# A change to a kernel

A Trainium2 kernel in raw Bass. Each change is traced through the code before it is run; then its result is given, and at the end why.

## The inputs

From the reference program:

~~~python
kernel_name = 'mk_sandwich_d1_jaxref_r8_ff4c01'
_drawn_inputs = setup_inputs
def setup_inputs(seed: int=0):
    np.random.seed(seed)
    _w = jnp.asarray
    def _L0_attn_setup():
        import jax, jax.numpy as jnp
        import numpy as np
        B, S, EMB = (2, 256, 512)
        NHEADS, KVHEADS, HEAD_D = (32, 8, 128)
        SPLITS = (NHEADS * HEAD_D, KVHEADS * HEAD_D, KVHEADS * HEAD_D)
        key = jax.random.key(seed)
        k1, k2, k3 = jax.random.split(key, 3)
        q = jax.random.normal(k1, (B, S, EMB), dtype=jnp.float32)
        w_qkv = jax.random.normal(k2, (sum(SPLITS), EMB), dtype=jnp.float32) * 0.02
        w_dense = jax.random.normal(k3, (EMB, NHEADS * HEAD_D), dtype=jnp.float32) * 0.02
        return {'q': q, 'w_qkv': w_qkv, 'w_dense': w_dense}
    _L0_attn_in = _L0_attn_setup()
    def _L0_ffn_setup():
        import jax, jax.numpy as jnp
        import numpy as np
        BS = 128
        FP8_MAX = 448.0
        def act_quant(x):
            T, K = x.shape
            xb = x.reshape(T, K // BS, BS)
            amax = jnp.max(jnp.abs(xb), axis=-1)
            scale = amax / FP8_MAX + 1e-12
            xq = (xb / scale[:, :, None]).reshape(T, K)
            return (xq, scale)
        def linear_dsv3(x, wq, w_scale):
            T, K = x.shape
            N = wq.shape[0]
            xq, xs = act_quant(x)
            xdq = (xq.reshape(T, K // BS, BS) * xs[:, :, None]).reshape(T, K)
            wdq = (wq.reshape(N // BS, BS, K // BS, BS) * w_scale[:, None, :, None]).reshape(N, K)
            return xdq @ wdq.T
        key = jax.random.key(seed)
        ks = jax.random.split(key, 4)
        DIM, INTER = (512, 1792)
        def make_qweight(k, n, m):
            w = jax.random.normal(k, (n, m), dtype=jnp.float32) * 0.02
            wb = w.reshape(n // BS, BS, m // BS, BS)
            amax = jnp.max(jnp.abs(wb), axis=(1, 3))
            scale = amax / FP8_MAX + 1e-12
            wq = (wb / scale[:, None, :, None]).reshape(n, m)
            return (wq, scale)
        x = jax.random.normal(ks[0], (2, 128, DIM), dtype=jnp.float32)
        w1, w1_scale = make_qweight(ks[1], INTER, DIM)
        w3, w3_scale = make_qweight(ks[2], INTER, DIM)
        w2, w2_scale = make_qweight(ks[3], DIM, INTER)
        return {'x': x, 'w1': w1, 'w1_scale': w1_scale, 'w3': w3, 'w3_scale': w3_scale, 'w2': w2, 'w2_scale': w2_scale}
    _L0_ffn_in = _L0_ffn_setup()
    _d = {'L0_attn_q': _L0_attn_in['q'], 'L0_attn_w_qkv': _L0_attn_in['w_qkv'], 'L0_attn_w_dense': _L0_attn_in['w_dense'], 'L0_ffn_w1': _L0_ffn_in['w1'], 'L0_ffn_w1_scale': _L0_ffn_in['w1_scale'], 'L0_ffn_w3': _L0_ffn_in['w3'], 'L0_ffn_w3_scale': _L0_ffn_in['w3_scale'], 'L0_ffn_w2': _L0_ffn_in['w2'], 'L0_ffn_w2_scale': _L0_ffn_in['w2_scale']}
    _x0 = _d['L0_attn_q']
    _d['L0_attn_q'] = jax.random.normal(jax.random.fold_in(jax.random.key(seed), 1), (1, 1024, 512), dtype=_x0.dtype)
    del _x0
    return _d
def setup_inputs(seed=0):
    import zlib
    import numpy as np
    out = dict(_drawn_inputs(seed))
    spreads = {}
    factors = {}
    for name, (base, spread) in spreads.items():
        noise = np.random.default_rng([zlib.crc32(name.encode()), seed]).standard_normal(out[name].shape)
        drawn = base * np.exp(spread * noise) if base else spread * noise
        out[name] = jnp.asarray(drawn.astype(out[name].dtype))
    for name, factor in factors.items():
        out[name] = (out[name] * factor).astype(out[name].dtype)
    return out
~~~

## The kernel

This version passes the check below. Parts that the changes do not touch are left out, as marked.

~~~python
from contextlib import ExitStack
import concourse.bass as bass
from concourse import mybir
F32 = mybir.dt.float32
F32R = mybir.dt.float32r
ALU = mybir.AluOpType
ACT = mybir.ActivationFunctionType
AXX = mybir.AxisListType.X
P = 128
BANK = 512
NEG = -1.0e38
EPS = 1e-5
FP8_MAX = 448.0
SCALE_FLOOR = 1e-12
def sandwich_kernel(nc, x, w_attn, w_dense, w_up, w_down, s_up, s_down, out):
    S, D = x.shape
    G = w_attn.shape[0]
    KT = D // P
    WC = w_attn.shape[3]
    HG = WC // P - 2
    NT = S // P
    NH = S // BANK
    C = w_up.shape[0]
    CW = w_up.shape[3] // 2
    CB = CW // P
    SCALE = float(P) ** -0.5
    K_COL, V_COL = HG * P, (HG + 1) * P
# ... lines 28 to 53 stand in the diff
        def sem(name):
            return ctx.enter_context(nc.semaphore(name))
        xnT_hi = sb("xnT_hi", [P, KT, S], F32R)
        xnT_lo_at = nc.sbuf_base
        xnT = [xnT_hi, sb("xnT_lo", [P, KT, S], F32R)]
        w = [sb(f"w_{p}", [P, KT, WC], F32R) for p in ("hi", "lo")]
        qT = [sb(f"qT_{p}", [P, HG, S], F32R) for p in ("hi", "lo")]
        kT = [sb(f"kT_{p}", [P, S], F32R) for p in ("hi", "lo")]
        v = [sb(f"v_{p}", [P, NT, P], F32R) for p in ("hi", "lo")]
        wd = [sb(f"wd_{p}", [P, HG, D], F32R) for p in ("hi", "lo")]
        pT = [sb(f"pT_{p}", [P, NT, BANK], F32R) for p in ("hi", "lo")]
        oT = [sb(f"oT_{p}", [P, BANK], F32R) for p in ("hi", "lo")]
        probs = sb("probs", [P, HG, S])
        vt = sb("vt", [P, BANK])
        xt = probs[:].rearrange("p h (u d) -> p (h u) d", d=D)
# ... lines 69 to 71 left out
        ident = sb("ident", [P, P])
# ... lines 73 to 75 left out
        lsum = sb("lsum", [P, HG])
        rsum = sb("rsum", [P, HG])
        st = sb("st", [P, NT, 6])
        mv = sb("mv", [P, NT, 2])
        mv1 = sb("mv1", [P, NT, 2])
        rstd = sb("rstd", [P, NT])
        rstd1 = sb("rstd1", [P, NT])
        half = sb("half", [P, 1])
# ... lines 84 to 90 left out
        xn1T = [xnT_hi[:], pT[1][:].rearrange("p j c -> p (j c)").rearrange("p (k s) -> p k s", k=KT)]
# ... lines 92 to 94 left out
        raw_w = raw[:].rearrange("p (k c) -> p k c", k=KT)
        raw_wd = raw[:, 0:HG * D].rearrange("p (h d) -> p h d", h=HG)
        UPC = KT * 2 * CW
        raw_up = raw[:, 0:UPC].rearrange("p (k c) -> p k c", k=KT)
        raw_down = raw[:, UPC:UPC + CB * D].rearrange("p (k d) -> p k d", k=CB)
        psS = ctx.enter_context(nc.psum_tensor("psS", [P, 2, S], F32))
        psT = ctx.enter_context(nc.psum_tensor("psT", [P, 2, BANK], F32))
        psOY = ctx.enter_context(nc.psum_tensor("psOY", [P, 2, BANK], F32))
# ... lines 103 to 108 stand in the diff
        out_done = sem("out_done")
        raw_free = sem("raw_free")
        const_ready = sem("const_ready")
# ... lines 112 to 114 left out
        w_ready = sem("w_ready")
        wd_ready = sem("wd_ready")
        stat_x, stat_y, stat_x1, stat_fin = (sem(f"stat_{n}") for n in ("x", "y", "x1", "fin"))
        rstd_x, rstd_y, rstd_x1, rstd_fin = (sem(f"rstd_{n}") for n in ("x", "y", "x1", "fin"))
        own_step = sem("own_step")
        xn_ready = sem("xn_ready")
        xn1_ready = sem("xn1_ready")
        t_full = sem("t_full")
        t_hi = sem("t_hi")
        t_done = sem("t_done")
        s_full = sem("s_full")
        s_done = sem("s_done")
        e_done = sem("e_done")
        r_done = sem("r_done")
        p_ready = sem("p_ready")
        o_full = sem("o_full")
        o_hi = sem("o_hi")
        o_done = sem("o_done")
        y_full = sem("y_full")
# ... lines 134 to 147 left out
        d_done = sem("d_done")
        z_ready = sem("z_ready")
        fin_ready = sem("fin_ready")
# ... lines 151 to 170 stand in the diff
            sp.dma_start(raw_wd, w_dense[0]).then_inc(wd_in, 16)
            with sp.Fori(0, G - 1) as g:
                sp.wait_ge(raw_free, 2 * g + 2)
                sp.dma_start(raw_w, w_attn[g + 1]).then_inc(w_in, 16)
                sp.wait_ge(raw_free, 2 * g + 3)
                sp.dma_start(raw_wd, w_dense[g + 1]).then_inc(wd_in, 16)
            sp.wait_ge(raw_free, 2 * G)
            sp.dma_start(raw_up, w_up[0]).then_inc(ffn_in, 16)
            sp.dma_start(raw_down, w_down[0]).then_inc(ffn_in, 16)
            sp.wait_ge(t_full, T_LAST)
# ... lines 181 to 191 left out
        def _(pool):
            STEP_GROUP = KT + HG
            STEP_FFN = G * STEP_GROUP
            PIECES = KT + CB
            def inverse_root(rs, means, i, stat, done):
                pool.wait_ge(stat, i + 1)
                nc.gpsimd.tensor_tensor(rs[:, i:i + 1], means[:, i, 1:2], half[:], ALU.pow).then_inc(done, 1)
            def split(parts, source, step, done):
                wait_apart()
                nc.gpsimd.tensor_scalar(parts[0], source, 1.0, 1.0, ALU.mult, ALU.mult).then_inc(pool_step, 1)
                pool.wait_ge(pool_step, step)
# ... lines 203 to 210 stand in the diff
                                        ALU.mult, ALU.mult).then_inc(p_ready, 1)
            def split_projections(g, k):
                split([t[:, k, :] for t in w], raw_w[:, k, :], g * STEP_GROUP + k + 1, w_ready)
                if k == KT - 1:
                    pool.wait_ge(w_ready, g * KT + KT)
                    pool.sem_inc(raw_free, 1)
            def split_dense(g):
                pool.wait_ge(wd_in, 16 * g + 16)
                for h in range(HG):
                    split([t[:, h, :] for t in wd], raw_wd[:, h, :], g * STEP_GROUP + KT + h + 1, wd_ready)
                pool.wait_ge(wd_ready, g * HG + HG)
                pool.sem_inc(raw_free, 1)
            def prepare(c, slot, k):
                if k < KT:
                    source, parts = raw_up[:, k, :], [t[:, k, 0:2 * CW] for t in (w, qT)[slot]]
                    table, at, n, done = s_up_b, c * (KT * 2 * CB) + k * 2 * CB, 2 * CB, up_ready
                else:
                    source, parts = raw_down[:, k - KT, :], [t[:, slot * CB + k - KT, :] for t in wd]
                    table, at, n, done = s_down_b, c * (CB * D // P) + (k - KT) * (D // P), D // P, down_ready
                blocks = source.rearrange("p (n c) -> p n c", c=P)
                scales = table[:, bass.ds(at, n)].unsqueeze(2).broadcast_to([P, n, P])
                step = STEP_FFN + c * (2 * PIECES) + 2 * k
                nc.gpsimd.tensor_tensor(blocks, blocks, scales, ALU.mult).then_inc(pool_step, 1)
                pool.wait_ge(pool_step, step + 1)
                split(parts, source, step + 2, done)
                if k == PIECES - 1:
                    pool.wait_ge(up_ready, c * KT + KT)
                    pool.wait_ge(down_ready, c * CB + CB)
                    pool.sem_inc(raw_free, 1)
# ... lines 240 to 268 left out
            nc.gpsimd.memset(half[:], -0.5).then_inc(const_ready, 1)
            nc.gpsimd.memset(ident[:], 0.0).then_inc(const_ready, 1)
            nc.gpsimd.memset(mask[:], 0.0).then_inc(const_ready, 1)
            pool.wait_ge(const_ready, 3)
            nc.gpsimd.affine_select(out=ident[:], in_=ident[:], compare_op=ALU.not_equal, fill=1.0, base=0,
                                    pattern=[[-1, P]], channel_multiplier=1).then_inc(const_ready, 1)
            nc.gpsimd.affine_select(out=mask[:, S - P:S], in_=mask[:, S - P:S], compare_op=ALU.is_ge, fill=NEG,
                                    base=0, pattern=[[-1, P]], channel_multiplier=1).then_inc(const_ready, 1)
            nc.gpsimd.memset(y[:], 0.0).then_inc(const_ready, 1)
# ... lines 278 to 332 stand in the diff
                        pool.wait_ge(ffn_in, 64)
                    if n <= PIECES:
                        prepare(1, 1, n - 1)
# ... lines 336 to 339 left out
            feed_forward_chunk(C - 1, 0, False)
            for s in range(NT - 2, NT + 1):
# ... lines 342 to 399 stand in the diff
                    hi_of_hidden(n - 2, n % 2)
            with act.Fori(0, (C - 1) // 2) as r:
# ... lines 402 to 407 left out
        def _(dve):
            own = [0]
            def link(instruction):
                own[0] += 1
                instruction.then_inc(own_step, 1)
# ... lines 413 to 490 stand in the diff
            def residual(s):
                i = ORDER[s]
                dve.wait_ge(rstd_y, s + 1)
                link(normalise(y[:, i, :], y[:, i, :], mv, rstd, s))
                dve.wait_ge(x_in[i], 32)
                link(nc.vector.tensor_tensor(x1[:, i, :], x1[:, i, :], y[:, i, :], ALU.add))
                statistics(x1[:, i, :], s, mv1, stat_x1)
            def scaled_norm(s):
                i, slot = ORDER[s], s % 2
                dve.wait_ge(rstd_x1, s + 1)
                link(normalise(y[:, i, :], x1[:, i, :], mv1, rstd1, s))
                link(block_max(y[:, i, :], amax[:, slot, :]))
                link(block_scale(qs[:, slot, :], amax[:, slot, :]))
                nc.vector.reciprocal(qr[:, slot, :], qs[:, slot, :]).then_inc(scaled, 1)
# ... lines 505 to 519 left out
            def lo_of_hidden(n, slot):
                dve.wait_ge(ht_hi, n + 1)
                lo_part(hT[1][:, slot, :], psS[:, slot, BANK:BANK + CW], hT[0][:, slot, :]).then_inc(ht_done, 1)
            def add_down(n, s, first):
                dve.wait_ge(d_full, n + 1)
                tile, bank = y[:, ORDER[s], :], psOY[:, s % 2, :]
                if first:
                    nc.vector.tensor_copy(tile, bank).then_inc(d_done, 1)
                else:
                    nc.vector.tensor_tensor(tile, bank, tile, ALU.add).then_inc(d_done, 1)
# ... lines 530 to 568 stand in the diff
                    lo_of_hidden(n - 2, n % 2)
                if n >= 3:
# ... lines 571 to 596 left out
        def _(pe):
            def product(dst, pieces, **flags):
                terms = [t for lhs, rhs in pieces for t in split_passes(lhs, rhs)]
# ... lines 600 to 633 stand in the diff
                    last = product(psS[:, h % 2, at + key:at + key + cols],
# ... lines 635 to 658 stand in the diff
                    if s == 0:
                        pe.wait_ge(wd_ready, g * HG + HG)
                terms = split_passes([t[:, h * P:(h + 1) * P] for t in oT], [t[:, h, :] for t in wd])
                for k, (a, b) in enumerate(terms):
# ... lines 663 to 702 stand in the diff
                product(psS[:, slot, 0:BANK], [([t[:, m, i * P:(i + 1) * P] for t in xn1T], [t[:, m, :] for t in up])
                                               for m in range(KT)]).then_inc(gu_full, 1)
            def turn_hidden(n, slot):
# ... lines 706 to 708 left out
                for m in range(CB):
                    last = nc.tensor.transpose(psS[:, slot, BANK + m * P:BANK + (m + 1) * P],
                                               h_sb[:, slot, m * P:(m + 1) * P], ident[:])
                last.then_inc(ht_full, 1)
            def down(n, slot, weights):
# ... lines 714 to 716 left out
                product(psOY[:, slot, :], [([t[:, slot, m * P:(m + 1) * P] for t in hT],
                                            [t[:, weights * CB + m, :] for t in wd])
# ... lines 719 to 736 stand in the diff
                        pe.wait_ge(s_done, G * NT * HG + 2)
                    pe.wait_ge(t_done, T_ATT + n)
                    gate_up(n - 1, (n - 1) % 2, ORDER[n - 1], up_place[0])
                if n >= 3:
                    if n == 3:
                        pe.wait_ge(down_ready, CB)
                        pe.wait_ge(y_done, G * NT + 1)
# ... lines 744 to 760 left out
def kernel(L0_attn_q, L0_attn_w_qkv, L0_attn_w_dense, L0_ffn_w1, L0_ffn_w1_scale, L0_ffn_w3, L0_ffn_w3_scale,
# ... lines 762 to 766 left out
    S, D = x.shape
    KT, G, HG, C = D // P, 8, 4, 7
# ... lines 769 to 772 left out
    w_attn = rows.reshape(G, (HG + 2) * P, KT, P).transpose(0, 3, 2, 1)
# ... lines 774 to 776 left out
    CW = F // C
    CB = CW // P
# ... lines 779 to 784 left out
    arrays, args = {}, []
# ... lines 786 to 793 left out
~~~

## The check

Each version is built for the chip and then run in the instruction-level simulator with its race detector on. The run must end, and the outputs must be finite and agree with the reference within bounds. A version can fail by a data race, a semaphore race, a deadlock, NaN or inf, wrong values, a read of memory that it has not written, or a refusal by the build. The simulator fills memory that was never written with NaN and refuses most reads of bytes that still belong to an earlier tile.

## Change 1, to the kernel above

~~~diff
--- before.py
+++ after.py
@@ -28,26 +28,80 @@
     TPB = BANK // P
     assert D == BANK and HG == TPB and HG * P == D and C % 2 == 1 and 2 * CW == BANK and NH == 2
     ORDER = [t for a in range(NT // 2) for t in (a, NT - 1 - a)]
-    PROJECTIONS = [("K", 0), ("VT", 0), ("Q", 0, 0), ("V", 0), ("Y",), ("Q", 0, 1), ("Q", 0, 2), ("Q", 0, 3),
-                   ("K", 1), ("VT", 1), ("Q", 1, 0), ("S", 0), ("S", 1), ("V", 1), ("S", 2), ("S", 3),
-                   ("E", 0), ("E", 1), ("Q", 1, 1), ("E", 2), ("E", 3), ("Q", 1, 2), ("Q", 1, 3)]
-    T_PRO = NT
-    T_OF = {what: k for k, what in enumerate(p for p in PROJECTIONS if p[0] not in "SEY")}
-    VT_USES = [T_OF["VT", half] for half in range(NH)]
     def p_banks(s):
         return (ORDER[s] + TPB) // TPB
-    T_P = [len(T_OF)]
-    for s in range(NT):
-        T_P.append(T_P[-1] + HG * p_banks(s))
-    T_GROUP = T_P[NT]
-    T_ATT = T_PRO + G * T_GROUP
-    H_GROUP = T_GROUP - NH
-    T_LAST = T_PRO + (G - 1) * T_GROUP + T_P[0]
-    assert T_PRO % 2 == 0 and T_GROUP % 2 == 0
-    def hi_count(k):
-        return k + 1 - sum(k > u for u in VT_USES)
-    def p_use(s, h, b):
-        return T_P[s] + b * HG + h
+    def step_items(s, last):
+        items, following, two = [], s < NT - 1, p_banks(s) == 2
+        shares = [[], [0], [1], [2, 3]] if following else [[], [], [0, 1], [2, 3]]
+        for h in range(HG):
+            items.append(("P", s, 0, h))
+            if following:
+                items.append(("S", s + 1, h))
+            elif h == 1 and not last:
+                items.append(("K", 0))
+            if following and h >= 1:
+                items.append(("E", s + 1, h - 1))
+            if s >= 1:
+                items += [("Y", s - 1, head) for head in shares[h]]
+            if last and h == 1 and s >= 2:
+                items.append(("NB", s - 2))
+            if last and h == 2 and s >= 3:
+                items.append(("NC", s - 3))
+        if not following and not last:
+            items.append(("Q", 0, 0))
+        if two:
+            for h in range(HG):
+                items.append(("P", s, 1, h))
+                if following and h == 0:
+                    items.append(("E", s + 1, HG - 1))
+                items.append(("PV", s, h))
+        items += [("PV", s, j) for j in range(HG if two else 0, ORDER[s] + 1)]
+        if s >= 1:
+            items.append(("A", s - 1))
+            if last:
+                items.append(("NA", s - 1))
+        items.append(("O", s))
+        if following and not two:
+            items.append(("E", s + 1, HG - 1))
+        if 1 <= s <= KT:
+            items.append(("W", s - 1))
+        return items
+    ENDING = [("K", 1), ("S", 0, 0), ("VT", 1), ("S", 0, 1), ("Q", 1, 0), ("V", 1), ("S", 0, 2), ("S", 0, 3),
+              ("E", 0, 0), ("E", 0, 1), ("Q", 1, 1), ("E", 0, 2), ("E", 0, 3), ("Q", 1, 2), ("Q", 1, 3)]
+    PROLOGUE = [*(("X", i) for i in range(TPB)), ("K", 0), ("X", 4), ("Q", 0, 0), ("X", 5), ("VT", 0), ("X", 6),
+                ("Q", 0, 1), ("X", 7), ("V", 0), ("Q", 0, 2), ("Q", 0, 3)] + ENDING
+    GROUP = ([item for s in range(NT) for item in step_items(s, False)]
+             + [("VT", 0), ("Q", 0, 1), ("V", 0), *(("Y", NT - 1, h) for h in range(HG)), ("D",), ("Q", 0, 2),
+                ("Q", 0, 3), ("A", NT - 1)] + ENDING)
+    LAST_GROUP = [item for s in range(NT) for item in step_items(s, True)]
+    def turns(items):
+        return [item for item in items if item[0] in ("X", "K", "Q", "VT", "V", "P")]
+    def copies(items):
+        return [item for item in turns(items) if item[0] != "VT"]
+    class Part:
+        def __init__(self, items, g, uses, hi_copies):
+            self.items, self.g, self.uses, self.hi_copies = items, g, uses, hi_copies
+            self.first = items is PROLOGUE
+            self.turn = {item: k for k, item in enumerate(turns(items))}
+            self.copy = {item: k for k, item in enumerate(copies(items))}
+        def bank(self, item):
+            return self.turn[item] % 2
+        def use(self, item):
+            return self.uses + self.turn[item]
+        def hi(self, item):
+            return self.hi_copies + self.copy[item] + 1
+    T_PRO, T_GROUP = len(turns(PROLOGUE)), len(turns(GROUP))
+    H_PRO, H_GROUP = len(copies(PROLOGUE)), len(copies(GROUP))
+    T_LAST = T_PRO + (G - 1) * T_GROUP
+    T_ATT = T_LAST + len(turns(LAST_GROUP))
+    H_ATT = H_PRO + (G - 1) * H_GROUP + len(copies(LAST_GROUP))
+    assert T_PRO % 2 == 0 and T_GROUP % 2 == 0 and T_ATT % 2 == 0
+    def prologue():
+        return Part(PROLOGUE, -1, 0, 0)
+    def group(g):
+        return Part(GROUP, g, T_GROUP * g + T_PRO, H_GROUP * g + H_PRO)
+    def last_group():
+        return Part(LAST_GROUP, G - 1, T_LAST, H_PRO + (G - 1) * H_GROUP)
     with ExitStack() as ctx:
         def sb(name, shape, dt=F32):
             return ctx.enter_context(nc.sbuf_tensor(name, shape, dt))
@@ -103,6 +157,7 @@
         psO, psY = psOY[:, 0, :], psOY[:, 1, :]
         x_in = [sem(f"x_in{i}") for i in range(NT)]
         scales_in = sem("scales_in")
+        w0_in = [sem(f"w0_in{k}") for k in range(KT)]
         w_in = sem("w_in")
         wd_in = sem("wd_in")
         ffn_in = sem("ffn_in")
@@ -151,20 +206,37 @@
         block = ctx.enter_context(nc.Block())
         def score_offset(i):
             return P if (i + 1) * P > BANK and (i + 1) * P % BANK == P else 0
-        def banks_of(s):
-            return [(b, h) for b in range(p_banks(s)) for h in range(HG)]
-        def p_piece(t, s, h, b):
-            return t[:, b * TPB:min((b + 1) * TPB, ORDER[s] + 1), h * P:(h + 1) * P]
+        def softmax_count(part, s, h):
+            return (part.g + (1 if s == 0 else 0)) * (NT * HG) + s * HG + h + 1
+        def behind(item):
+            back = {len(turns(p)) - 1 - turns(p).index(item) for p in (PROLOGUE, GROUP)}
+            assert len(back) == 1
+            return back.pop()
+        def tile_of(t, i):
+            return t[:, :, i * P:(i + 1) * P]
+        def free_size(ap):
+            return ap.shape[1] * (ap.shape[2] if len(ap.shape) == 3 else 1)
+        def turned(item):
+            kind, *a = item
+            if kind == "X":
+                return [tile_of(t, a[0]) for t in xnT]
+            if kind == "K":
+                return [t[:, a[0] * BANK:(a[0] + 1) * BANK] for t in kT]
+            if kind == "Q":
+                return [t[:, a[1], a[0] * BANK:(a[0] + 1) * BANK] for t in qT]
+            if kind == "V":
+                return [t[:, a[0] * TPB:(a[0] + 1) * TPB, :] for t in v]
+            s, b, h = a
+            return [t[:, b * TPB:min((b + 1) * TPB, ORDER[s] + 1), h * P:(h + 1) * P] for t in pT]
         def split_passes(a, b):
             (a_hi, a_lo), (b_hi, b_lo) = a, b
             return [(a_hi, b_hi), (a_hi, b_lo), (a_lo, b_hi)]
         @block.sync
         def _(sp):
-            sp.dma_start(xt[:, 0, :], x[0:P, :]).then_inc(x_in[0], 16)
-            sp.dma_start(xt[:, 1, :], x[P:2 * P, :]).then_inc(x_in[1], 16)
-            sp.dma_start(raw_w, w_attn[0]).then_inc(w_in, 16)
-            for i in range(2, NT):
+            for i in range(NT):
                 sp.dma_start(xt[:, i, :], x[i * P:(i + 1) * P, :]).then_inc(x_in[i], 16)
+                if i < KT:
+                    sp.dma_start(raw_w[:, i, :], w_attn[0][:, i, :]).then_inc(w0_in[i], 16)
             for table, source in ((s_up_b, s_up), (s_down_b, s_down)):
                 sp.dma_start(table[:], source.broadcast_to([P, source.shape[1]])).then_inc(scales_in, 16)
             sp.wait_ge(raw_free, 1)
@@ -203,8 +275,8 @@
                 nc.gpsimd.tensor_tensor(parts[1], source, parts[0].bitcast(F32), ALU.subtract).then_inc(done, 1)
             def wait_apart():
                 pool.sem_inc(pool_passed, 1)
-            def norm_head(g, s, h):
-                pool.wait_ge(r_done, g * (NT * HG) + s * HG + h + 1)
+            def norm_head(part, s, h):
+                pool.wait_ge(r_done, softmax_count(part, s, h))
                 wait_apart()
                 cols = (ORDER[s] + 1) * P
                 nc.gpsimd.tensor_scalar(probs[:, h, 0:cols], probs[:, h, 0:cols], rsum[:, h:h + 1], 1.0,
@@ -278,55 +350,53 @@
             for i in range(NT):
                 inverse_root(rstd, mv, i, stat_x, rstd_x)
                 if i < KT:
-                    if i == 0:
-                        pool.wait_ge(w_in, 16)
+                    pool.wait_ge(w0_in[i], 16)
                     split_projections(0, i)
             split_dense(0)
             for h in range(HG):
-                norm_head(0, 0, h)
+                norm_head(prologue(), 0, h)
             with pool.Fori(0, G - 1) as g:
-                for s in range(NT - 1):
-                    for h in range(HG):
-                        norm_head(g, s + 1, h)
-                    if s == 1:
-                        pool.wait_ge(w_in, 16 * g + 32)
-                        pool.wait_ge(t_full, T_PRO + g * T_GROUP + T_P[0])
-                    if 1 <= s <= KT:
-                        split_projections(g + 1, s - 1)
-                pool.wait_ge(y_full, g * NT + NT)
-                split_dense(g + 1)
-                for h in range(HG):
-                    norm_head(g + 1, 0, h)
+                part = group(g)
+                for kind, *args in part.items:
+                    if kind == "E":
+                        norm_head(part, *args)
+                    elif kind == "W":
+                        if args == [0]:
+                            pool.wait_ge(w_in, 16 * g + 16)
+                            pool.wait_ge(t_full, part.uses)
+                        split_projections(g + 1, *args)
+                    elif kind == "D":
+                        pool.wait_ge(y_full, g * NT + NT)
+                        split_dense(g + 1)
             def residual_roots(s):
                 inverse_root(rstd1, mv1, s, stat_x1, rstd_x1)
             def quantise_tile(s):
                 pool.wait_ge(scaled, s + 1)
                 quantise(y[:, ORDER[s], :], qs[:, s % 2, :], qr[:, s % 2, :], xn1_ready)
-            for s in range(NT):
-                for h in range(HG):
-                    if s < NT - 1:
-                        norm_head(G - 1, s + 1, h)
-                    if h == 1 and s >= 2:
-                        residual_roots(s - 2)
-                    if h == 2 and s >= 3:
-                        quantise_tile(s - 3)
-                if s >= 1:
-                    inverse_root(rstd, mv, s - 1, stat_y, rstd_y)
-                if s == 1:
-                    pool.wait_ge(scales_in, 32)
-                    pool.wait_ge(ffn_in, 32)
-                    pool.wait_ge(t_full, T_LAST)
-                if 1 <= s <= KT:
-                    prepare(0, 0, s - 1)
+            part = last_group()
+            for kind, *args in part.items:
+                if kind == "E":
+                    norm_head(part, *args)
+                elif kind == "W":
+                    if args == [0]:
+                        pool.wait_ge(scales_in, 32)
+                        pool.wait_ge(ffn_in, 32)
+                        pool.wait_ge(t_full, T_LAST)
+                    prepare(0, 0, *args)
+                elif kind == "NA":
+                    inverse_root(rstd, mv, *args, stat_y, rstd_y)
+                elif kind == "NB":
+                    residual_roots(*args)
+                elif kind == "NC":
+                    quantise_tile(*args)
             inverse_root(rstd, mv, NT - 1, stat_y, rstd_y)
             for n in range(NT + 1):
                 if n < 2:
                     residual_roots(NT - 2 + n)
                 if n < 3:
                     quantise_tile(NT - 3 + n)
-                if n == 0:
-                    for k in range(KT, PIECES):
-                        prepare(0, 0, k)
+                if n < CB:
+                    prepare(0, 0, KT + n)
                 if n >= 1:
                     quantise_hidden(n - 1, (n - 1) % 2)
                     if n == 1:
@@ -342,58 +412,40 @@
                 finish(s)
         @block.scalar
         def _(act):
-            def hi_of_turn(dst, g, k):
-                act.wait_ge(t_full, g * T_GROUP + T_PRO + k + 1)
-                src = psT[:, k % 2, :]
-                if dst.shape[1:] != src.shape[1:]:
-                    src = psT[:, k % 2, 0:dst.shape[1] * P].rearrange("p (a b) -> p a b", b=P)
+            def hi_of_turn(dst, bank, count):
+                act.wait_ge(t_full, count)
+                src = psT[:, bank, 0:free_size(dst)]
+                if len(dst.shape) == 3:
+                    src = src.rearrange("p (a b) -> p a b", b=P)
                 nc.scalar.copy(dst, src).then_inc(t_hi, 1)
-            def exponentials(g, s, h):
-                act.wait_ge(s_done, g * (NT * HG) + 2 + s * HG + h + 1)
+            def exponentials(part, s, h):
+                act.wait_ge(s_done, 2 + softmax_count(part, s, h))
                 row = probs[:, h, 0:(ORDER[s] + 1) * P]
                 nc.scalar.activation(row, row, ACT.Exp, bias=negmax[:, h:h + 1], scale=-1.0,
                                      accum_out=lsum[:, h:h + 1]).then_inc(e_done, 1)
-            def projections(g):
-                for what in PROJECTIONS:
-                    kind, args = what[0], what[1:]
-                    if kind == "K":
-                        hi_of_turn(kT[0][:, args[0] * BANK:(args[0] + 1) * BANK], g, T_OF[what])
-                    elif kind == "Q":
-                        hi_of_turn(qT[0][:, args[1], args[0] * BANK:(args[0] + 1) * BANK], g, T_OF[what])
-                    elif kind == "V":
-                        hi_of_turn(v[0][:, args[0] * TPB:(args[0] + 1) * TPB, :], g, T_OF[what])
+            def attention(part):
+                for item in part.items:
+                    kind, *args = item
+                    if item in part.copy:
+                        hi_of_turn(turned(item)[0], part.bank(item), part.use(item) + 1)
                     elif kind == "E":
-                        exponentials(g, 0, args[0])
-            def steps(g):
-                for s in range(NT):
-                    for b, h in banks_of(s):
-                        hi_of_turn(p_piece(pT[0], s, h, b), g, p_use(s, h, b))
-                        if s < NT - 1 and b == 0 and h >= 1:
-                            exponentials(g, s + 1, h - 1)
-                        if s < NT - 1 and (b, h) == (0, HG - 1):
-                            exponentials(g, s + 1, HG - 1)
-                    act.wait_ge(o_full, g * NT + s + 1)
-                    nc.scalar.copy(oT[0][:], psO).then_inc(o_hi, 1)
-            def hi_of_xn(dst, i, slot, count):
-                act.wait_ge(t_full, count)
-                nc.scalar.copy(dst[:, :, i * P:(i + 1) * P],
-                               psT[:, slot, :].rearrange("p (a b) -> p a b", b=P)).then_inc(t_hi, 1)
+                        exponentials(part, *args)
+                    elif kind == "O":
+                        act.wait_ge(o_full, part.g * NT + args[0] + 1)
+                        nc.scalar.copy(oT[0][:], psO).then_inc(o_hi, 1)
             def silu_gate(n, slot):
                 act.wait_ge(gu_full, n + 1)
                 nc.scalar.activation(g_sb[:, slot, :], psS[:, slot, 0:CW], ACT.Silu).then_inc(g_done, 1)
             def hi_of_hidden(n, slot):
                 act.wait_ge(ht_full, n + 1)
                 nc.scalar.copy(hT[0][:, slot, :], psS[:, slot, BANK:BANK + CW]).then_inc(ht_hi, 1)
-            for i in range(NT):
-                hi_of_xn(xnT[0], i, i % 2, i + 1)
-            projections(0)
+            attention(prologue())
             with act.Fori(0, G - 1) as g:
-                steps(g)
-                projections(g + 1)
-            steps(G - 1)
+                attention(group(g))
+            attention(last_group())
             for n in range(NT + 1):
                 if n < NT:
-                    hi_of_xn(xn1T[0], ORDER[n], n % 2, T_ATT + n + 1)
+                    hi_of_turn(tile_of(xn1T[0], ORDER[n]), n % 2, T_ATT + n + 1)
                 if n >= 1:
                     silu_gate(n - 1, (n - 1) % 2)
                 if n >= 2:
@@ -413,78 +465,67 @@
                 dve.wait_ge(own_step, own[0])
             def lo_part(dst, psum, hi):
                 return nc.vector.tensor_tensor(dst, psum, hi.bitcast(F32), ALU.subtract)
-            def lo_of_turn(parts, g, k):
-                dst = parts[1]
-                dve.wait_ge(t_hi, g * H_GROUP + T_PRO + hi_count(k))
-                src = psT[:, k % 2, :]
-                if dst.shape[1:] != src.shape[1:]:
-                    src = psT[:, k % 2, 0:dst.shape[1] * P].rearrange("p (a b) -> p a b", b=P)
-                lo_part(dst, src, parts[0]).then_inc(t_done, 1)
-            def copy_vt(g, half):
-                k = T_OF["VT", half]
-                dve.wait_ge(t_full, g * T_GROUP + T_PRO + k + 1)
-                nc.vector.tensor_copy(vt[:], psT[:, k % 2, :]).then_inc(t_done, 1)
-            def masked_max(g, s, h):
-                dve.wait_ge(s_full, g * (NT * HG) + s * HG + h + 1)
+            def lo_of_turn(parts, bank, count):
+                dve.wait_ge(t_hi, count)
+                src = psT[:, bank, 0:free_size(parts[1])]
+                if len(parts[1].shape) == 3:
+                    src = src.rearrange("p (a b) -> p a b", b=P)
+                lo_part(parts[1], src, parts[0]).then_inc(t_done, 1)
+            def masked_max(part, s, h):
+                dve.wait_ge(s_full, softmax_count(part, s, h))
                 dve.sem_inc(dve_passed, 1)
                 cols, at = (ORDER[s] + 1) * P, score_offset(ORDER[s])
                 nc.vector.tensor_tensor_reduce(out=probs[:, h, 0:cols], in0=psS[:, h % 2, at:at + cols],
                                                in1=mask[:, S - cols:S], scale=-SCALE, scalar=-NEG,
                                                op0=ALU.add, op1=ALU.min,
                                                accum_out=negmax[:, h:h + 1]).then_inc(s_done, 1)
-            def invert_sum(g, s, h):
-                dve.wait_ge(e_done, g * (NT * HG) + s * HG + h + 1)
-                nc.vector.reciprocal(rsum[:, h:h + 1], lsum[:, h:h + 1]).then_inc(r_done, 1)
-            def add_projection(g, s):
-                dve.wait_ge(y_full, g * NT + s + 1)
+            def add_projection(part, s):
+                dve.wait_ge(y_full, part.g * NT + s + 1)
                 tile = y[:, ORDER[s], :]
                 nc.vector.tensor_tensor(tile, psY, tile, ALU.add).then_inc(y_done, 1)
-            def projections(g, finish_group=False):
-                for what in PROJECTIONS:
-                    kind, args = what[0], what[1:]
-                    if kind == "Y" and finish_group:
-                        add_projection(g - 1, NT - 1)
-                    if kind == "K":
-                        lo_of_turn([t[:, args[0] * BANK:(args[0] + 1) * BANK] for t in kT], g, T_OF[what])
-                    elif kind == "Q":
-                        lo_of_turn([t[:, args[1], args[0] * BANK:(args[0] + 1) * BANK] for t in qT], g, T_OF[what])
-                    elif kind == "V":
-                        lo_of_turn([t[:, args[0] * TPB:(args[0] + 1) * TPB, :] for t in v], g, T_OF[what])
-                    elif kind == "VT":
-                        copy_vt(g, args[0])
+            def attention(part):
+                for item in part.items:
+                    kind, *args = item
+                    if kind == "X":
+                        i = args[0]
+                        if i + 1 < NT:
+                            normalise_x(i + 1)
+                        if i + 2 < NT:
+                            x_statistics(i + 2)
+                    if kind == "VT":
+                        dve.wait_ge(t_full, part.use(item) + 1)
+                        nc.vector.tensor_copy(vt[:], psT[:, part.bank(item), :]).then_inc(t_done, 1)
+                    elif item in part.copy:
+                        lo_of_turn(turned(item), part.bank(item), part.hi(item))
                     elif kind == "S":
-                        masked_max(g, 0, args[0])
+                        masked_max(part, *args)
                     elif kind == "E":
-                        invert_sum(g, 0, args[0])
-            def steps(g, between=None):
-                for s in range(NT):
-                    for b, h in banks_of(s):
-                        lo_of_turn([p_piece(t, s, h, b) for t in pT], g, p_use(s, h, b))
-                        if s < NT - 1 and b == 0:
-                            masked_max(g, s + 1, h)
-                            if h >= 1:
-                                invert_sum(g, s + 1, h - 1)
-                        if s < NT - 1 and (b, h) == (p_banks(s) - 1, 0 if b else HG - 1):
-                            invert_sum(g, s + 1, HG - 1)
-                        if between and b == 0:
-                            between(s, h)
-                    if s >= 1:
-                        add_projection(g, s - 1)
-                        if between:
-                            between(s, HG)
-                    dve.wait_ge(o_hi, g * NT + s + 1)
-                    lo_part(oT[1][:], psO, oT[0][:]).then_inc(o_done, 1)
+                        dve.wait_ge(e_done, softmax_count(part, *args))
+                        h = args[1]
+                        nc.vector.reciprocal(rsum[:, h:h + 1], lsum[:, h:h + 1]).then_inc(r_done, 1)
+                    elif kind == "A":
+                        add_projection(part, *args)
+                    elif kind == "O":
+                        dve.wait_ge(o_hi, part.g * NT + args[0] + 1)
+                        lo_part(oT[1][:], psO, oT[0][:]).then_inc(o_done, 1)
+                    elif kind == "NA":
+                        output_statistics(*args)
+                    elif kind == "NB":
+                        residual(*args)
+                    elif kind == "NC":
+                        scaled_norm(*args)
             def statistics(src, s, means, done):
                 link(nc.vector.bn_stats(st[:, s, :], src))
                 link(nc.vector.bn_aggr(means[:, s, :], st[:, s, :]))
                 nc.vector.tensor_scalar(means[:, s, 1:2], means[:, s, 1:2], EPS, None, ALU.add).then_inc(done, 1)
             def normalise(dst, src, means, rs, s):
                 return nc.vector.tensor_scalar(dst, src, means[:, s, 0:1], rs[:, s:s + 1], ALU.subtract, ALU.mult)
-            def lo_of_xn(parts, i, slot, count):
-                dve.wait_ge(t_hi, count)
-                cols = slice(i * P, (i + 1) * P)
-                lo_part(parts[1][:, :, cols], psT[:, slot, :].rearrange("p (a b) -> p a b", b=P),
-                        parts[0][:, :, cols]).then_inc(t_done, 1)
+            def x_statistics(i):
+                dve.wait_ge(x_in[i], 16)
+                statistics(xt[:, i, :], i, mv, stat_x)
+            def normalise_x(i):
+                dve.wait_ge(rstd_x, i + 1)
+                normalise(xt[:, i, :], xt[:, i, :], mv, rstd, i).then_inc(xn_ready, 1)
             def output_statistics(s):
                 dve.wait_ge(y_done, (G - 1) * NT + s + 2)
                 statistics(y[:, ORDER[s], :], s, mv, stat_y)
@@ -530,39 +571,25 @@
             dve.sem_inc(s_done, 2)
             dve.sem_inc(o_done, 1)
             dve.sem_inc(y_done, 1)
-            for i in range(NT + 2):
-                if i < NT:
-                    dve.wait_ge(x_in[i], 16)
-                    statistics(xt[:, i, :], i, mv, stat_x)
-                if 1 <= i <= NT:
-                    dve.wait_ge(rstd_x, i)
-                    normalise(xt[:, i - 1, :], xt[:, i - 1, :], mv, rstd, i - 1).then_inc(xn_ready, 1)
-                if i >= 2:
-                    lo_of_xn(xnT, i - 2, i % 2, i - 1)
+            x_statistics(0)
+            x_statistics(1)
+            normalise_x(0)
             dve.wait_ge(const_ready, 6)
-            projections(0)
+            attention(prologue())
             with dve.Fori(0, G - 1) as g:
-                steps(g)
-                projections(g + 1, finish_group=True)
-            def norms(s, h):
-                if h == 1 and s >= 2:
-                    residual(s - 2)
-                if h == 2 and s >= 3:
-                    scaled_norm(s - 3)
-                if h == HG:
-                    output_statistics(s - 1)
-            steps(G - 1, norms)
-            add_projection(G - 1, NT - 1)
+                attention(group(g))
+            attention(last_group())
+            add_projection(last_group(), NT - 1)
             output_statistics(NT - 1)
             for n in range(NT + 1):
+                if n < NT:
+                    lo_of_turn([tile_of(t, ORDER[n]) for t in xn1T], n % 2, H_ATT + n + 1)
+                    if n >= NT - 2:
+                        link(nc.vector.memset(y[:, ORDER[n], :], 0.0))
                 if n < 2:
                     residual(NT - 2 + n)
                 if n < 3:
                     scaled_norm(NT - 3 + n)
-                if n < NT:
-                    lo_of_xn(xn1T, ORDER[n], n % 2, T_PRO + G * H_GROUP + n + 1)
-                    if n >= NT - 2:
-                        link(nc.vector.memset(y[:, ORDER[n], :], 0.0))
                 if n >= 1:
                     make_hidden(n - 1, (n - 1) % 2)
                 if n >= 2:
@@ -600,34 +627,38 @@
                 for k, (a, b) in enumerate(terms):
                     last = nc.tensor.matmul(dst, a, b, start=(k == 0), stop=(k == len(terms) - 1))
                 return last
-            def turn_ring(g, k):
-                pe.wait_ge(t_done, g * T_GROUP + T_PRO + k - 1)
-                return psT[:, k % 2, :]
-            def project(g, k, col, half):
-                bank = turn_ring(g, k)
-                product(bank, [([t[:, m, col:col + P] for t in w],
-                                [t[:, m, half * BANK:(half + 1) * BANK] for t in xnT])
-                               for m in range(KT)]).then_inc(t_full, 1)
-            def turn_tile(src, i, ready, count, uses):
+            def turn_bank(part, item):
+                if not part.first or part.turn[item] >= 2:
+                    pe.wait_ge(t_done, part.use(item) - 1)
+                return psT[:, part.bank(item), :]
+            def project(part, item, col, half, first=False):
+                bank = turn_bank(part, item)
+                for m in range(KT):
+                    if first:
+                        pe.wait_ge(w_ready, (part.g + 1) * KT + m + 1)
+                    terms = split_passes([t[:, m, col:col + P] for t in w],
+                                         [t[:, m, half * BANK:(half + 1) * BANK] for t in xnT])
+                    for k, (a, b) in enumerate(terms):
+                        last = nc.tensor.matmul(bank, a, b, start=(m == 0 and k == 0), stop=(m == KT - 1 and k == 2))
+                last.then_inc(t_full, 1)
+            def turn_tile(bank, src, ready, count):
                 pe.wait_ge(ready, count)
-                if uses + i >= 2:
-                    pe.wait_ge(t_done, uses + i - 1)
                 for m in range(KT):
-                    last = nc.tensor.transpose(psT[:, i % 2, m * P:(m + 1) * P], src[:, m * P:(m + 1) * P], ident[:])
+                    last = nc.tensor.transpose(bank[:, m * P:(m + 1) * P], src[:, m * P:(m + 1) * P], ident[:])
                 last.then_inc(t_full, 1)
-            def turn_values(g, b):
-                pe.wait_ge(t_done, g * T_GROUP + T_PRO + T_OF["VT", b] + 1)
-                bank = turn_ring(g, T_OF["V", b])
+            def turn_values(part, item):
+                bank = turn_bank(part, item)
+                pe.wait_ge(t_done, part.use(("VT", item[1])) + 1)
                 for m in range(TPB):
                     last = nc.tensor.transpose(bank[:, m * P:(m + 1) * P], vt[:, m * P:(m + 1) * P], ident[:])
                 last.then_inc(t_full, 1)
-            def scores(g, s, h):
+            def scores(part, s, h):
                 i = ORDER[s]
                 if s == 0 and h == 0:
-                    pe.wait_ge(t_done, g * T_GROUP + T_PRO + T_OF["Q", 0, HG - 1] + 1)
-                if s == 1 and h == 0:
-                    pe.wait_ge(t_done, g * T_GROUP + T_PRO + T_P[0])
-                pe.wait_ge(s_done, g * (NT * HG) + s * HG + h + 1)
+                    pe.wait_ge(t_done, part.use(("Q", 0, HG - 1)) + 1)
+                if s == 1:
+                    pe.wait_ge(t_done, part.uses - behind(("Q", 1, h)))
+                pe.wait_ge(s_done, softmax_count(part, s, h))
                 at, key = score_offset(i), 0
                 while key < (i + 1) * P:
                     cols = max(2 * P, min(BANK - (at + key) % BANK, (i + 1) * P - key))
@@ -635,24 +666,26 @@
                                    [([t[:, h, i * P:(i + 1) * P] for t in qT], [t[:, key:key + cols] for t in kT])])
                     key += cols
                 last.then_inc(s_full, 1)
-            def turn_probs(g, s, h, b):
+            def turn_probs(part, item):
+                _, s, b, h = item
+                bank = turn_bank(part, item)
                 if b == 0:
-                    pe.wait_ge(p_ready, g * (NT * HG) + s * HG + h + 1)
-                bank = turn_ring(g, p_use(s, h, b))
+                    pe.wait_ge(p_ready, part.g * (NT * HG) + s * HG + h + 1)
                 for j in range(b * TPB, min((b + 1) * TPB, ORDER[s] + 1)):
                     last = nc.tensor.transpose(bank[:, (j % TPB) * P:(j % TPB + 1) * P],
                                                probs[:, h, j * P:(j + 1) * P], ident[:])
                 last.then_inc(t_full, 1)
-            def weighted_values(g, s, j):
+            def weighted_values(part, s, j):
                 if j == 0:
-                    pe.wait_ge(o_done, g * NT + s + 1)
+                    pe.wait_ge(o_done, part.g * NT + s + 1)
                 if j % TPB == 0:
-                    pe.wait_ge(t_done, g * T_GROUP + T_PRO + p_use(s, HG - 1, j // TPB) + 1)
+                    pe.wait_ge(t_done, part.use(("P", s, j // TPB, HG - 1)) + 1)
                 for k, (a, b) in enumerate(split_passes([t[:, j, :] for t in v], [t[:, j, :] for t in pT])):
                     last = nc.tensor.matmul(psO, a, b, start=(j == 0 and k == 0), stop=(j == ORDER[s] and k == 2))
                 if j == ORDER[s]:
                     last.then_inc(o_full, 1)
-            def output_share(g, s, h):
+            def output_share(part, s, h):
+                g = part.g
                 if h == 0:
                     pe.wait_ge(o_done, g * NT + s + 2)
                     pe.wait_ge(y_done, g * NT + s + 1)
@@ -663,40 +696,29 @@
                     last = nc.tensor.matmul(psY, a, b, start=(h == 0 and k == 0), stop=(h == HG - 1 and k == 2))
                 if h == HG - 1:
                     last.then_inc(y_full, 1)
-            def projections(g, finish_group=False):
-                pe.wait_ge(w_ready, KT * g + KT)
-                pe.wait_ge(t_done, NT // 2)
-                for what in PROJECTIONS:
-                    kind, args = what[0], what[1:]
-                    if kind == "Y" and finish_group:
-                        for h in range(HG):
-                            output_share(g - 1, NT - 1, h)
-                    if what == ("K", 1):
-                        pe.wait_ge(t_done, NT)
-                    if kind == "K":
-                        project(g, T_OF[what], K_COL, args[0])
+            def attention(part):
+                for item in part.items:
+                    kind, *args = item
+                    if kind == "X":
+                        turn_tile(turn_bank(part, item), xt[:, args[0], :], xn_ready, args[0] + 1)
+                    elif kind == "K":
+                        if part.first:
+                            pe.wait_ge(t_done, part.use(("X", (args[0] + 1) * TPB - 1)) + 1)
+                        project(part, item, K_COL, args[0], first=(args[0] == 0))
                     elif kind == "VT":
-                        project(g, T_OF[what], V_COL, args[0])
+                        project(part, item, V_COL, args[0])
                     elif kind == "Q":
-                        project(g, T_OF[what], args[1] * P, args[0])
+                        project(part, item, args[1] * P, args[0])
                     elif kind == "V":
-                        turn_values(g, args[0])
+                        turn_values(part, item)
                     elif kind == "S":
-                        scores(g, 0, args[0])
-            def steps(g):
-                shares, last_shares = [[], [0], [1], [2, 3]], [[], [], [0, 1], [2, 3]]
-                for s in range(NT):
-                    for b, h in banks_of(s):
-                        turn_probs(g, s, h, b)
-                        if b == 0:
-                            if s < NT - 1:
-                                scores(g, s + 1, h)
-                            for head in (shares if s < NT - 1 else last_shares)[h] if s >= 1 else []:
-                                output_share(g, s - 1, head)
-                        else:
-                            weighted_values(g, s, h)
-                    for j in range(HG if p_banks(s) > 1 else 0, ORDER[s] + 1):
-                        weighted_values(g, s, j)
+                        scores(part, *args)
+                    elif kind == "P":
+                        turn_probs(part, item)
+                    elif kind == "PV":
+                        weighted_values(part, *args)
+                    elif kind == "Y":
+                        output_share(part, *args)
             def gate_up(n, slot, i, up):
                 if not isinstance(n, int) or n >= 2:
                     pe.wait_ge(h_made, n - 1)
@@ -719,18 +741,16 @@
                                            for m in range(CB)]).then_inc(d_full, 1)
             up_place = [[t[:, :, 0:2 * CW] for t in w], [t[:, :, 0:2 * CW] for t in qT]]
             pe.wait_ge(const_ready, 4)
-            for i in range(NT):
-                turn_tile(xt[:, i, :], i, xn_ready, i + 1, 0)
-            projections(0)
+            attention(prologue())
             with pe.Fori(0, G - 1) as g:
-                steps(g)
-                projections(g + 1, finish_group=True)
-            steps(G - 1)
+                attention(group(g))
+            attention(last_group())
             for h in range(HG):
-                output_share(G - 1, NT - 1, h)
+                output_share(last_group(), NT - 1, h)
             for n in range(NT + 1):
                 if n < NT:
-                    turn_tile(y[:, ORDER[n], :], n, xn1_ready, n + 1, T_ATT)
+                    pe.wait_ge(t_done, T_ATT + n - 1)
+                    turn_tile(psT[:, n % 2, :], y[:, ORDER[n], :], xn1_ready, n + 1)
                 if n >= 1:
                     if n == 1:
                         pe.wait_ge(up_ready, KT)
~~~

### Trace

1. Hunks in order.
 - Tables: `PROJECTIONS`, `T_P` and `hi_count` become item lists `PROLOGUE`, `GROUP`, `LAST_GROUP` with a `Part` giving bank, use and hi counts.
 - Semaphores: new `w0_in[k]`.
 - Helpers and SP: x tiles and `w_attn[0]` slices interleave.
 - Pool: walks items; `w_in` counts drop by 16; down pieces spread over n=0,1.
 - ACT and DVE: walk items; x statistics interleave with X turns; the tail moves the lo copy ahead of `residual`.
 - PE: per-slice `w_ready` waits in K0, per-head wait for step 1 scores, K0/Q00 of the next group inside step 7.

2. Counts. `ORDER` is 0,7,1,6,2,5,3,4; tiles 0–3 take one bank and 4–7 two, so P turns number 4·12=48. PROLOGUE turns: 8 X, K0, Q00, VT0, Q01, V0, Q02, Q03, then K1, VT1, Q10, V1, Q11, Q12, Q13, which is 22. GROUP: 48+14=62. T_LAST=22+7·62=456 and T_ATT=504, all even, so `turn % 2` agrees with the bank across parts. Copies leave out VT: 20, 60, H_ATT=20+420+48=488. The old total, 8+14+7·62, is also 456, so unchanged users such as `sp.wait_ge(t_full, T_LAST)` keep their meaning.

3. Is a psT bank rewritten early? `pe.wait_ge(t_done, part.use(item) - 1)` for use u means turns 0..u-2 are finished, including the last use of that bank. In the prologue it is skipped only for turns 0 and 1. ACT waits `t_full` u+1, and DVE waits `t_hi` at the copy count, so the two engines do not read one bank together. VT has only a DVE reader, waiting `t_full`. K0 in step 7 is just another numbered turn between P(7,0,1) and P(7,0,2). The tail wait `T_ATT + n - 1` follows the same rule. Every bank reuse is covered.

4. Prologue data. X0–X3 are turns 0–3 and K0 is turn 4; K0 waits `t_done` ≥ use(X3)+1=4, so xnT half 0 is written in both parts. X7 is turn 11 and K1 waits 12. Q00, VT0 and the others before K1 read half 0 only.
DVE starts with statistics 0 and 1, then `normalise_x(0)`; at X(i) it normalises i+1 and measures i+2, all before the lo copy. At X0 it waits `rstd_x` 2, which Pool gives at i=1 after `stat_x` 2, already issued. At X6 it normalises 7 and has no tile 8; X7 does neither. PE X(i) waits `xn_ready` i+1. No circular wait forms.

5. xt shares bytes with probs. Could S(0,0) overwrite an unturned x? S(0,0) follows K1 and X7 on PE, whose matmuls complete in program order according to the Trainium skill's TensorE page; `masked_max` waits `s_full`. All x transposes have finished by then.

6. Weights. Pool waits `w0_in[i]` 16 before slice i, each with its own semaphore. K0 waits `w_ready` m+1, raised by the lo part after the hi part was waited on through `pool_step`; later projections come after K0 on PE. `w_in` now counts only groups 1 onward: at g=0 the wait is 16, for `w_attn[1]`, sent after `raw_free` 2. At g=6 it is 112, the seventh load. Overwriting w first waits `t_full` ≥ part.uses, after which every projection reading the old w has completed. The wd reload waits `raw_free` 1, raised after `w_ready` 4.

7. Step 7 K0 and Q00. Do they overwrite kT or qT still in use? S(7,0..3) is emitted in step 6, ahead of K0 on PE, and ACT writes kT only after K0's `t_full`. Q00 likewise. V0 is turned after PV(7,4), so v is free. vt is rewritten by VT0 after the old V1, and by VT1 after V0. `turn_values` waits use(VT)+1. Program order plus `t_full` closes this.

8. Scores. Prologue g=-1 gives `softmax_count` 1..4 for step 0; group 0 steps 1–7 give 5..32; its ENDING gives 33. The sequence is unbroken. For step 1, `behind` is 4 for Q10 and 2,1,0 for Q11..Q13; group 0 waits 18, 20, 21, 22, exactly index+1, and K1 precedes them. psS reuse waits `s_done`, prefilled with 2.
Does masked max of step s+1 overwrite probabilities still to be turned in P(s,1,h)? A two-bank step before another step is followed by tile 1, 2 or 3, so at most 512 columns are written while P(s,1,h) reads from 512 up. Disjoint.

9. E(s+1,3) now follows O(s) on ACT for one-bank steps. O(s) needs P(s) and PV(s), neither needing E(s+1,3), and P(s+1,0,3) comes later. lsum, rsum and negmax reuse is chained through `p_ready`, PE and `s_full`. All engines follow one list, and each item's waits point to the same or earlier items, so this move cannot close a cycle.

10. Output projection. Y(7) waits `o_done` 8g+9 and `y_done` 8g+8; both O7 and A6 precede it on DVE. A7 now follows Q03, but psY is next written in step 1 of the following group, waiting `y_done` 8g+9, which includes A7. D waits `y_full` 8g+8 before wd changes. oT's next hi copy needs PV(0) of the following group, after Y7.

11. Last group. Pool NA(s-1) may precede E(s+1,3), but DVE has the same order: A, NA, O, E. NB(s-2) needs a root from the preceding step, NC(s-3) the root of the preceding NB. W waits `t_full` 456 before touching w.

12. Tail. DVE n=0 copies lo of turn 0, needing `xn1_ready` 1; tiles 0..4 were quantised earlier. `scaled_norm` 5,6,7 run at n=0,1,2, well before lo copies 5,6,7. CB=2, so Pool prepares pieces 4 and 5 at n=0,1, before its `ffn_in` 64 wait; PE needs `down_ready` at n=3. wd is no longer read since `stat_y` 8 follows the last Y. Step numbers stay absolute; quantise's body is not printed, but prepare's constants take no account of its place.

13. Shapes. The hi/lo helper slices `free_size` columns and splits only for 3-D destinations: X gives 4·128, P up to 4·128, K and Q 512 flat. Loop expressions use int·register and additions or subtractions of integers; `2 + softmax_count(...)` is int first, a form the printed prepare also uses.

14. Weighing. No fault was met. The riskiest access is the next group's K0 overwriting kT during step 7, closed by S(7,*) preceding it on PE and ACT's `act.wait_ge(t_full, count)`. The remaining doubt lies in unprinted lines that may name removed helpers and in the detector's strictness. The version is expected to pass.

Verdict before the run: it passes the check (chance of passing: 86 in 100).

### Result

The version passed the check.

## Why change 1 passed

A near version deadlocked:

~~~text
DeadlockException: Deadlock detected!
simulate(): machine quiescent with 9 timeline(s) still parked — deadlock:
  Core 0: PL waits for DVE, DVE waits for ACT, ACT waits for PE, PE waits for PL.
  The program has branches, so an instruction said to be still to come may never run.
  Core 0: PL is stuck at I-237 (EventSemaphore, just before kernel.py:282): r_done (Sem141) is 4 and must be >= 5. DVE I-2189 (Reciprocal, kernel.py:505) would add 1, but comes 11 instructions after I-2171, where DVE is stuck; 59 more instructions would add to it.
[cut]
~~~

From that version to this one:

~~~diff
--- before.py
+++ after.py
@@ -671,5 +671,5 @@
                 bank = turn_bank(part, item)
                 if b == 0:
-                    pe.wait_ge(p_ready, softmax_count(part, s, h))
+                    pe.wait_ge(p_ready, part.g * (NT * HG) + s * HG + h + 1)
                 for j in range(b * TPB, min((b + 1) * TPB, ORDER[s] + 1)):
                     last = nc.tensor.transpose(bank[:, (j % TPB) * P:(j % TPB + 1) * P],
~~~

The easiest place to break is the meaning of step 0 inside a group. `ENDING` closes every `GROUP`, so its `("E", 0, h)` items prepare the next group's softmax, and `softmax_count` adds one to `part.g` when `s == 0`. A `("P", 0, 0, h)` item at the head of the list turns probabilities of the current group. Its wait must not add that one, and `turn_probs` has `part.g * (NT * HG) + s * HG + h + 1`: 1 to 4 for group 0, which the prologue's four `norm_head` calls supply.

The near version used `softmax_count(part, s, h)` there. For group 0 it asks `p_ready` for 33, which only the group's own `ENDING` would raise, later in the same list. For `s >= 1` both forms agree.

The message fits. Pool waits for `r_done` >= 5, which is `softmax_count` for step 1, head 0, and the value is 4, so all four prologue heads were done. PE waits for Pool, ACT for PE and DVE for ACT. The text is cut before PE's own wait; the one differing line makes `p_ready` the likely one. The rule is from the code: a wait's count must belong to the same item or to one earlier in the shared order, unless its producer can reach the later item while the waiting engine stands still.

On a chip. No chip run of this version is shown, and a pass in the simulator leaves that open.

The trace in hindsight. The forecast was right. Step 8 came nearest: it worked out that `softmax_count` gives 1..4 in the prologue, 5..32 for group 0's steps 1 to 7 and 33 from `ENDING`. It applied this to scores only. The `p_ready` wait in `turn_probs`, which must use the other form, was never recounted. Step 9's "each item's waits point to the same or earlier items" holds here, but was stated without that count. The run settles step 14's doubt about removed names, and the detector found no race on this run. Steps 12 and 14 leaned on lines that are not printed, such as the body of `quantise`.

To carry over. When one helper counts produced items and an item list ends with the next group's step 0, recount each consumer's wait for step 0 separately, since it may belong to the current group while the producer in the same part belongs to the next.
